# A change to a kernel

A Trainium2 kernel in raw Bass. Each change is traced through the code before it is run; then its result is given, and at the end why.

## The inputs

From the reference program:

~~~python
kernel_name = 'mk_adj_resnorm_d2_adj_r2_3b7705'
~~~

The reference program's inputs, by name, type and shape:

~~~text
x: float32 [4096, 256]
adj: int32 [4096, 4096]
L0_gnn_W_self: float32 [256, 256]
L0_gnn_b_self: float32 [256]
L0_gnn_W_nb: float32 [256, 256]
L0_gnn_b_nb: float32 [256]
L0_gnn_W_comb: float32 [512, 256]
L0_gnn_b_comb: float32 [256]
L1_gnn_WQ: float32 [256, 256]
L1_gnn_WK: float32 [256, 256]
L1_gnn_WV: float32 [256, 256]
L1_gnn_we: float32 [1, 32]
L1_gnn_be: float32 [1]
~~~

## The kernel

This version passes the check below. Parts that the changes do not touch are left out, as marked.

~~~python
from contextlib import ExitStack
import concourse.bass as bass
from concourse import mybir
ALU = mybir.AluOpType
ACT = mybir.ActivationFunctionType
F32 = mybir.dt.float32
F16 = mybir.dt.float16
I32 = mybir.dt.int32
U32 = mybir.dt.uint32
U16 = mybir.dt.uint16
BF16 = mybir.dt.bfloat16
AX_X = mybir.AxisListType.X
AX_XY = mybir.AxisListType.XY
P = 128
N = 4096
D = 256
HEADS = 8
HD = D // HEADS
TILES = N // P
KC = D // P
SCALING = HD ** -0.5
EPS = 1e-5
BIG = 1e30
CHUNKS = 8
CW = N // CHUNKS
SLOTS = 16
EB = 6
EDGES = EB * P
HALF = N // 2
SKIP = 2 * N
GT = 4
GROUPS = TILES // GT
GB = GT * EB
PT = 2
PAIRS = TILES // PT
PB = PT * EB
QW = D + HEADS
KVW = 2 * D
INFO = 2 + SLOTS
class At:
    def __init__(self, i, off, step=2):
        self.i, self.off, self.step = i, off, step
    def lin(self, a, b=0):
        c = a * self.off + b
        return c if self.i is None else self.i * (a * self.step) + c
    def back(self, n):
        return At(self.i, self.off - n, self.step)
def wait(eng, sem, value):
    if not isinstance(value, int) or value > 0:
        eng.wait_ge(sem, value)
def sparse_layer1(nc, g, dr):
    ctx = ExitStack()
    with ctx:
        def sb(name, shape, dt=F32):
            return ctx.enter_context(nc.sbuf_tensor(name, shape, dt))
        def sem(name):
            return ctx.enter_context(nc.semaphore(name))
        bank = g.bank
# ... lines 59 to 64 left out
        top = sb("p1_top", [P, GT, SLOTS])
# ... lines 66 to 71 left out
        sel = sb("p1_sel", [P, GT, EDGES], F16)
        selT = sb("p1_selT", [P, GB, P])
# ... lines 74 to 98 left out
        s_mk, s_key, s_found, s_top = sem("p1_mk_ready"), sem("p1_key_ready"), sem("p1_found_ready"), sem("p1_top_ready")
        s_deg, s_start, s_rstd, s_info, s_sel = sem("p1_deg_ready"), sem("p1_start_ready"), sem("p1_rstd"), sem("p1_info_ready"), sem("p1_sel_ready")
        s_einfo, s_ix, s_colu, s_selT = sem("p1_einfo_ready"), sem("p1_index_steps"), sem("p1_colu_ready"), sem("p1_selT_ready")
# ... lines 102 to 105 left out
        def hold(eng):
            g.hold(eng)
        iota_e = g.iota_e
        def group(a, ahead):
            if a.i is None and not 0 <= a.off + ahead < GROUPS:
                return None
            return a.back(-ahead)
        def steps(eng, step):
            for q in range(3):
                step(eng, At(None, q))
            with eng.Fori(0, (GROUPS - 4) // 2) as i:
                for half in range(2):
                    step(eng, At(i, 3 + half))
            for q in range(GROUPS - 1, GROUPS + 2):
                step(eng, At(None, q))
        with nc.Block() as block:
            def sp_group(sp, a):
                for k in range(GT):
                    wait(sp, s_mk, a.lin(GT, k + 1 - GT))
                    if a.i is not None:
                        hold(sp)
                    sp.dma_start(adjt[:, k, :], dr.adj[bass.ds(a.lin(GT * P, k * P), P), :]).then_inc(s_adj[k], 16)
            @block.sync
            def _(sp):
                sp_group(sp, At(None, 0))
                sp_group(sp, At(None, 1))
                with sp.Fori(1, GROUPS // 2) as i:
                    for half in range(2):
                        sp_group(sp, At(i, half))
            def pool_group(pool, a):
                for k in range(GT):
                    if k == 0:
                        pool.wait_ge(s_colu, a.lin(1, 1))
                    wait(pool, s_agg, a.lin(GT, k + 1 - GT))
                    if a.i is not None:
                        hold(pool)
                    for b in range(EB):
                        pool.indirect_dma_start(out=xg[:, k, b, :], out_offset=None, in_=dr.x,
                                                in_offset=bass.IndirectOffsetOnAxis(ap=colu[:, a.off % 2, k * EB + b:k * EB + b + 1], axis=0),
                                                bounds_check=N - 1, oob_is_err=False).then_inc(s_gather[k], 16)
# ... lines 146 to 161 left out
            def act_mask(act, a, k):
                act.wait_ge(s_adj[k], a.lin(16, 16))
                wait(act, s_key, a.lin(GT, k - 1))
                act.activation(mk[:, k % 2, :], adjt[:, k, :], ACT.Sign).then_inc(s_mk, 1)
            def act_means(act, a):
                for k in range(GT):
                    act.wait_ge(s_agg, a.lin(GT, (k | 1) + 1))
                    if k == 0:
                        act.wait_ge(s_colu, a.lin(1, 1))
                        wait(act, s_x1, a.lin(GT, 0))
                    act.activation(agg[:, k, :], bank[k // 2][:, (k % 2) * D:(k % 2 + 1) * D], ACT.Copy,
                                   scale=rdeg[:, a.off % 2, k:k + 1]).then_inc(s_aggsb, 1)
            def act_operands(act, a, tiles):
                for k in tiles:
                    act.wait_ge(s_T, a.lin(GT, k + 1))
                    wait(act, s_lin, a.lin(GT, k - 1))
                    act.activation(xaT[:, k % 2, :, :].rearrange("p c r -> p (c r)"), bank[2 + k % 2][:, :], ACT.Copy).then_inc(s_Tc, 1)
# ... lines 179 to 202 left out
            def act_selT(act, a):
                for j in range(GB // 8):
                    act.wait_ge(s_selps, a.lin(3, j + 1))
                    act.activation(selT[:, 8 * j:8 * j + 8, :].rearrange("p b r -> p (b r)"), bank[4 + j][:, :].bitcast(F16), ACT.Copy).then_inc(s_selT, 1)
            def act_load_x(act, a):
                act.dma_start(xt[:, a.off % 2, :, :], dr.x.rearrange("(t p) d -> p t d", p=P)[:, bass.ds(a.lin(GT), GT), :]).then_inc(s_x[a.off % 2], 16)
# ... lines 209 to 280 left out
            def pe_starts(pe, a):
                pe.wait_ge(s_deg, a.lin(1, 1))
                pe.matmul(bank[7][:, GB * INFO:GB * INFO + GT], g.below[:, :], deg_h[:, :], start=True, stop=True).then_inc(s_start, 1)
            def pe_info(pe, a):
                pe.wait_ge(s_info, a.lin(1, 1))
                pe.wait_ge(s_sel, a.lin(2, 2))
                for b in range(GB):
                    last = pe.matmul(bank[7][:, b * INFO:(b + 1) * INFO], sel[:, b // EB, (b % EB) * P:(b % EB + 1) * P],
                                     info[:, b // EB, :], start=True, stop=True)
                last.then_inc(s_einfo, 1)
            def pe_selT(pe, a):
                wait(pe, s_qkvc, a.lin(GT, -GT))
                for b in range(GB):
                    last = pe.transpose(bank[4 + b // 8][:, :].bitcast(F16)[:, (b % 8) * P:(b % 8 + 1) * P],
                                        sel[:, b // EB, (b % EB) * P:(b % EB + 1) * P], g.identh[:, :])
                    if b % 8 == 7:
                        last.then_inc(s_selps, 1)
            def pe_sums(pe, a, tiles):
                pe.wait_ge(s_selT, a.lin(3, 3))
                wait(pe, s_y, a.lin(GT, 0))
                for k in tiles:
                    pe.wait_ge(s_gather[k], a.lin(16 * EB, 16 * EB))
                    for b in range(EB):
                        last = pe.matmul(bank[k // 2][:, (k % 2) * D:(k % 2 + 1) * D], selT[:, k * EB + b, :], xg[:, k, b, :],
                                         start=(b == 0), stop=(b == EB - 1))
                    last.then_inc(s_agg, 1)
# ... lines 307 to 321 left out
            def x_count(a):
                return 16 * (a.off // 2 + 1) if a.i is None else a.i * 16 + 16 * (a.off // 2 + 1)
            def pe_linear(pe, a, k):
                pe.wait_ge(s_Tc, a.lin(GT, k + 1))
                reg = bank[k // 2][:, (k % 2) * D:(k % 2 + 1) * D]
                for c in range(2 * KC):
                    pe.matmul(reg, xaT[:, k % 2, c, :], g.w_fused[:, c, :], start=(c == 0), stop=False)
                pe.matmul(reg, g.ones[:, :], g.b_fused[:, :], start=False, stop=True).then_inc(s_lin, 1)
# ... lines 330 to 365 left out
            def _(pe):
                pe_prep(pe)
                steps(pe, pe_step)
                pe.wait_ge(s_flag, 4)
                pe.matmul(bank[7][0:1, 0:1], g.over[:, 3:4], g.ones_col[:, :], start=True, stop=True).then_inc(s_flag, 1)
            def dve_prep(dve):
                for i in range(5):
                    dve.wait_ge(s_wtr, i + 1)
                    dve.tensor_copy(g.w_t[:, i, :, :].rearrange("p c n -> p (c n)"), bank[i][:, :]).then_inc(s_wtc, 1)
                dve.wait_ge(s_fuse, 1)
                for half in range(2):
                    dve.tensor_copy(g.w_fused[:, half * KC:(half + 1) * KC, :].rearrange("p c n -> p (c n)"),
                                    bank[5 + half][:, :]).then_inc(s_fusec, 1)
                dve.tensor_copy(g.b_fused[:, :], bank[7][0:1, 0:D]).then_inc(s_fusec, 1)
                dve.tensor_copy(g.w_en[:, :, :].rearrange("p c h -> p (c h)"), bank[0][:, 0:KC * HEADS]).then_inc(s_fusec, 1)
                dve.tensor_scalar(g.be_row[:, :], g.ones[0:1, 0:HEADS], g.be_col[0:1, :], None, ALU.mult).then_inc(s_fusec, 1)
# ... lines 382 to 412 left out
            def dve_index(dve, a):
# ... lines 414 to 419 left out
                def step(j):
                    dve.wait_ge(s_ix, a.lin(n, j))
# ... lines 422 to 426 left out
                hold(dve)
                dve.tensor_reduce(deg, nz[:, :, :], AX_X, ALU.add).then_inc(s_ix, 1)
                dve_top(dve, a, GT - 1, 1)
                step(2)
                hold(dve)
                dve.tensor_copy(deg_h[:, :], deg).then_inc(s_deg, 1)
                dve.tensor_scalar(deg1[:, :], deg, 1.0, None, ALU.max).then_inc(s_ix, 1)
                dve_top(dve, a, GT - 1, 2)
                dve.wait_ge(s_top, a.lin(3 * GT, 3 * GT))
                dve.tensor_scalar(info[:, :, 2:INFO], top[:, :, :], -(1.0 + HALF), None, ALU.add).then_inc(s_info, 1)
                dve.tensor_scalar(deg_half[:, :], deg, 0.5, None, ALU.subtract).then_inc(s_ix, 1)
                step(3)
                dve.reciprocal(rdeg[:, a.off % 2, :], deg1[:, :])
# ... lines 440 to 458 left out
                dve.tensor_tensor(slotm, g.iota_s[:, :].unsqueeze(1).to_broadcast([P, GB, SLOTS]),
                                  slot_e[:, :].unsqueeze(2).to_broadcast([P, GB, SLOTS]), ALU.is_equal).then_inc(s_ix, 1)
                dve.tensor_scalar(g.shift_all[:, bass.ds(a.lin(GB), GB)], slot_e[:, :], 0.0, SLOTS - 1.0, ALU.max, ALU.min)
                step(6)
                dve.tensor_tensor(cs[:, :, :], slotm, e[:, :, 2:INFO], ALU.mult).then_inc(s_ix, 1)
                step(7)
                dve.tensor_reduce(colr[:, :], cs[:, :, :], AX_X, ALU.add).then_inc(s_ix, 1)
# ... lines 466 to 470 left out
            def dve_tail(dve, a):
# ... lines 472 to 489 left out
                dve.wait_ge(s_rstd, a.lin(1, 1))
                wait(dve, s_x1store, a.lin(16, 0))
                for k in range(GT):
                    dve.tensor_scalar(x1[:, k, :], y[:, k, :], mv[:, k, 0:1], rs[:, 2, k:k + 1], ALU.subtract, ALU.mult).then_inc(s_x1, 1)
            def dve_step(dve, a):
                here, before = group(a, 0), group(a, -2)
# ... lines 496 to 506 left out
            def dve_flag(dve):
# ... lines 508 to 520 left out
                dve.wait_ge(s_flag, 5)
                dve.tensor_scalar(g.flag[:, :], bank[7][0:1, 0:1], 1.0, None, ALU.mult).then_inc(s_flag, 1)
                dve.wait_ge(s_flag, 6)
            @block.vector
            def _(dve):
                dve.wait_ge(s_const, g.N_CONST + 2)
                steps(dve, dve_step)
                dve_flag(dve)
def sparse_layer2(nc, g, dr, m):
    bank = g.bank
    hold = g.hold
    def ring(a, j):
        return (PB // 2 * (a.off % 2) + j) % 4
    def sp_pair(sp, a, load, store):
        if load is not None:
            half = load.off % 2
            wait(sp, m.s_em, load.lin(1, -1))
            hold(sp)
            sp.dma_start(m.qt[:, half, :, :], dr.q.rearrange("(t p) d -> p t d", p=P)[:, bass.ds(load.lin(PT), PT), :]).then_inc(m.s_q[half], 16)
            wait(sp, m.s_res, load.lin(PT, -PT))
            hold(sp)
            sp.dma_start(m.x1t[:, half, :, :], dr.x1.rearrange("(t p) d -> p t d", p=P)[:, bass.ds(load.lin(PT), PT), :]).then_inc(m.s_x1[half], 16)
        if store is not None:
            sp.wait_ge(m.s_out, store.lin(PT, PT))
            hold(sp)
            sp.dma_start(dr.out.rearrange("(t p) d -> p t d", p=P)[:, bass.ds(store.lin(PT), PT), :], m.o_sb[:, :, :]).then_inc(m.s_store, 16)
    def count(a):
        c = 16 * (a.off // 2 + 1)
        return c if a.i is None else a.i * 16 + c
    def pool_gather(pool, a):
        half = a.off % 2
        pool.wait_ge(m.s_colu, a.lin(1, 1))
        wait(pool, m.s_prod, a.lin(PB // 2, -(PB // 2)))
        wait(pool, m.s_vw, a.lin(1, -1))
        hold(pool)
        for b in range(PB):
            pool.indirect_dma_start(out=m.kv[:, half, b, :], out_offset=None, in_=dr.kv,
                                    in_offset=bass.IndirectOffsetOnAxis(ap=m.colu[:, half, b:b + 1], axis=0),
                                    bounds_check=N - 1, oob_is_err=False).then_inc(m.s_gather[half], 16)
    def pool_weigh(pool, a):
        half = a.off % 2
        pool.wait_ge(m.s_w, a.lin(1, 1))
        wait(pool, m.s_o, a.lin(1, 0))
        pool.tensor_tensor(m.vw[:, :, :].rearrange("p b (h d) -> p b h d", d=HD),
                           m.kv[:, half, :, D:KVW].rearrange("p b (h d) -> p b h d", d=HD),
                           m.w[:, :, :].unsqueeze(3).to_broadcast([P, PB, HEADS, HD]), ALU.mult).then_inc(m.s_vw, 1)
    def act_sel(act, a):
        act.wait_ge(m.s_sel, a.lin(2, 2))
        wait(act, m.s_qe, a.lin(PB // 2, 0))
        act.activation(m.sel32[:, :, :], m.sel[:, a.off % 2, :, :], ACT.Copy).then_inc(m.s_sel32, 1)
    def act_selT(act, a):
        for j in range(2):
            act.wait_ge(m.s_selps, a.lin(2, j + 1))
            n = min(8, PB - 8 * j)
            act.activation(m.selT[:, a.off % 2, 8 * j:8 * j + n, :].rearrange("p b r -> p (b r)"),
                           bank[6][:, :].bitcast(F16)[:, 0:n * P], ACT.Copy).then_inc(m.s_selT, 1)
    def act_exp(act, a):
        act.wait_ge(m.s_sm, a.lin(6, 3))
        act.activation(m.att[:, :, :], m.att[:, :, :], ACT.Exp).then_inc(m.s_exp, 1)
    def act_sqrt(act, a):
        act.wait_ge(m.s_ln, a.lin(3, 3))
        act.activation(m.rs[:, 1, :], m.rs[:, 0, :], ACT.Sqrt).then_inc(m.s_sqrt, 1)
    def pe_queries(pe, a):
        half = a.off % 2
        pe.wait_ge(m.s_sel32, a.lin(1, 1))
        pe.wait_ge(m.s_q[half], count(a))
        for j in range(PB // 2):
            wait(pe, m.s_prod, a.lin(PB // 2, j - 3))
            for b in (2 * j, 2 * j + 1):
                last = pe.matmul(bank[ring(a, j)][:, (b % 2) * D:(b % 2 + 1) * D],
                                 m.sel32[:, b // EB, (b % EB) * P:(b % EB + 1) * P], m.qt[:, half, b // EB, 0:D],
                                 start=True, stop=True)
            last.then_inc(m.s_qe, 1)
    def pe_scores(pe, a):
        pe.wait_ge(m.s_rhs, a.lin(1, 1))
        pe.wait_ge(m.s_selT, a.lin(2, 2))
        for t in range(PT):
            for b in range(EB):
                last = pe.matmul(bank[4][:, t * P:(t + 1) * P], m.selT[:, a.off % 2, t * EB + b, :],
                                 m.rhs[:, t * EB + b, :], start=(b == 0), stop=(b == EB - 1))
        last.then_inc(m.s_s, 1)
    def pe_hard(pe, a):
        pe.wait_ge(m.s_hard, a.lin(1, 1))
        for b in range(PB):
            last = pe.matmul(bank[5][:, b * 2 * HEADS:(b + 1) * 2 * HEADS],
                             m.sel[:, a.off % 2, b // EB, (b % EB) * P:(b % EB + 1) * P],
                             m.hard[:, b // EB, :], start=True, stop=True)
        last.then_inc(m.s_hg, 1)
    def pe_selT(pe, a, j):
        pe.wait_ge(m.s_sel, a.lin(2, 2))
        wait(pe, m.s_selT, a.lin(2, j))
        for b in range(8 * j, min(8 * j + 8, PB)):
            last = pe.transpose(bank[6][:, :].bitcast(F16)[:, (b % 8) * P:(b % 8 + 1) * P],
                                m.sel[:, a.off % 2, b // EB, (b % EB) * P:(b % EB + 1) * P], g.identh[:, :])
        last.then_inc(m.s_selps, 1)
    def pe_sum(pe, a):
        pe.wait_ge(m.s_vw, a.lin(1, 1))
        wait(pe, m.s_res, a.lin(PT, 0))
        for t in range(PT):
            for b in range(EB):
                last = pe.matmul(bank[7][:, t * D:(t + 1) * D], m.selT[:, a.off % 2, t * EB + b, :],
                                 m.vw[:, t * EB + b, :], start=(b == 0), stop=(b == EB - 1))
        last.then_inc(m.s_o, 1)
    def dve_lists(dve, a):
        half = a.off % 2
        dve.tensor_copy(m.colu[:, half, :], g.colu_all[:, bass.ds(a.lin(PB), PB)]).then_inc(m.s_colu, 1)
        wait(dve, m.s_selT, a.lin(2, -2))
        hold(dve)
        for k in range(PT):
            last = dve.tensor_scalar(m.sel[:, half, k, :], g.iota_e[:, :], g.start_all[:, bass.ds(a.lin(PT, k), 1)],
                                     g.end_all[:, bass.ds(a.lin(PT, k), 1)], ALU.max, ALU.min)
        last.then_inc(m.s_sel, 1)
        dve.wait_ge(m.s_sel, a.lin(2, 1))
        dve.tensor_tensor(m.sel[:, half, :, :], m.sel[:, half, :, :], g.iota_e[:, :].unsqueeze(1).to_broadcast([P, PT, EDGES]),
                          ALU.is_equal).then_inc(m.s_sel, 1)
    def dve_products(dve, a):
        half = a.off % 2
        dve.wait_ge(m.s_gather[half], gathered(a))
        for j in range(PB // 2):
            dve.wait_ge(m.s_qe, a.lin(PB // 2, j + 1))
            dve.tensor_tensor(m.prod[:, 2 * j:2 * j + 2, :], bank[ring(a, j)][:, :].rearrange("p (b d) -> p b d", d=D),
                              m.kv[:, half, 2 * j:2 * j + 2, 0:D], ALU.mult).then_inc(m.s_prod, 1)
        dve.wait_ge(m.s_prod, a.lin(PB // 2, PB // 2))
        dve.tensor_reduce(m.se[:, :, :], m.prod[:, :, :].rearrange("p b (h d) -> p b h d", d=HD), AX_X, ALU.add).then_inc(m.s_se, 1)
        for k in range(PT):
            deg = g.deg_all[:, bass.ds(a.lin(PT, k), 1)]
            dve.tensor_scalar(m.past[:, 0, k, :], g.iota_s[:, :], deg, -BIG, ALU.is_ge, ALU.mult)
            dve.scalar_tensor_tensor(m.past[:, 1, k, :], g.iota_s[:, :], deg, g.two_to[:, :], ALU.is_lt, ALU.mult).then_inc(m.s_past, 1)
        dve.wait_ge(m.s_se, a.lin(1, 1))
        dve.tensor_tensor(m.rhs[:, :, :].rearrange("p b (h s) -> p b h s", h=HEADS),
                          g.slot_all[:, bass.ds(a.lin(PB), PB), :].unsqueeze(2).to_broadcast([P, PB, HEADS, SLOTS]),
                          m.se[:, :, :].unsqueeze(3).to_broadcast([P, PB, HEADS, SLOTS]), ALU.mult).then_inc(m.s_rhs, 1)
        dve.wait_ge(m.s_past, a.lin(2, 2))
        dve.tensor_tensor(m.em[:, :, :].rearrange("p t (h s) -> p t h s", h=HEADS),
                          m.past[:, 0, :, :].unsqueeze(2).to_broadcast([P, PT, HEADS, SLOTS]),
                          m.qt[:, half, :, D:QW].unsqueeze(3).to_broadcast([P, PT, HEADS, SLOTS]), ALU.add).then_inc(m.s_em, 1)
    def gathered(a):
        c = 16 * PB * (a.off // 2 + 1)
        return c if a.i is None else a.i * (16 * PB) + c
    def dve_softmax(dve, a):
        def by_head(x):
            return x.rearrange("p t (h s) -> p t h s", h=HEADS)
        def over_slots(x):
            return x.unsqueeze(3).to_broadcast([P, PT, HEADS, SLOTS])
        att = by_head(m.att[:, :, :])
        dve.wait_ge(m.s_s, a.lin(1, 1))
        dve.wait_ge(m.s_em, a.lin(1, 1))
        dve.tensor_tensor(m.att[:, :, :], bank[4][:, 0:PT * P].rearrange("p (t n) -> p t n", n=P), m.em[:, :, :], ALU.add).then_inc(m.s_sm, 1)
        dve.wait_ge(m.s_sm, a.lin(6, 1))
        dve.tensor_reduce(m.mx[:, 0, :, :], att, AX_X, ALU.max).then_inc(m.s_sm, 1)
        dve.wait_ge(m.s_sm, a.lin(6, 2))
        dve.tensor_tensor(att, att, over_slots(m.mx[:, 0, :, :]), ALU.subtract).then_inc(m.s_sm, 1)
        dve.wait_ge(m.s_exp, a.lin(1, 1))
        dve.tensor_reduce(m.mx[:, 1, :, :], att, AX_X, ALU.add).then_inc(m.s_sm, 1)
        dve.wait_ge(m.s_sm, a.lin(6, 4))
        dve.reciprocal(m.mx[:, 2, :, :], m.mx[:, 1, :, :]).then_inc(m.s_sm, 1)
        dve.wait_ge(m.s_sm, a.lin(6, 5))
        dve.tensor_tensor(att, att, over_slots(m.mx[:, 2, :, :]), ALU.mult).then_inc(m.s_sm, 1)
        dve.wait_ge(m.s_sm, a.lin(6, 6))
        dve.tensor_reduce(m.mx[:, 3, :, :], att, AX_X, ALU.max).then_inc(m.s_top, 1)
        dve.wait_ge(m.s_top, a.lin(3, 1))
        dve.tensor_tensor(by_head(m.top[:, :, :]), att, over_slots(m.mx[:, 3, :, :]), ALU.is_equal).then_inc(m.s_top, 1)
        dve.wait_ge(m.s_top, a.lin(3, 2))
        dve.tensor_tensor(by_head(m.top[:, :, :]), by_head(m.top[:, :, :]),
                          m.past[:, 1, :, :].unsqueeze(2).to_broadcast([P, PT, HEADS, SLOTS]), ALU.mult).then_inc(m.s_top, 1)
        dve.wait_ge(m.s_top, a.lin(3, 3))
        with nc.allow_low_precision("whole numbers up to 255"):
            dve.tensor_reduce(m.hard[:, :, :], m.top[:, :, :].rearrange("p t (n s) -> p t n s", s=8), AX_X, ALU.add).then_inc(m.s_hard, 1)
    def dve_weights(dve, a):
        dve.wait_ge(m.s_hg, a.lin(1, 1))
        bits = bank[5][:, 0:PB * 2 * HEADS].rearrange("p (b h n) -> p b h n", h=HEADS, n=2)
        dve.tensor_scalar(m.high[:, :, :], bits[:, :, :, 1], 256.0, None, ALU.mult).then_inc(m.s_bits, 1)
        dve.wait_ge(m.s_bits, a.lin(4, 1))
        dve.tensor_tensor(m.code[:, :, :], m.high[:, :, :], bits[:, :, :, 0], ALU.add).then_inc(m.s_bits, 1)
        dve.wait_ge(m.s_bits, a.lin(4, 2))
        dve.tensor_tensor(m.code[:, :, :], m.code[:, :, :],
                          g.shift_all[:, bass.ds(a.lin(PB), PB)].unsqueeze(2).to_broadcast([P, PB, HEADS]),
                          ALU.logical_shift_right).then_inc(m.s_bits, 1)
        dve.wait_ge(m.s_bits, a.lin(4, 3))
        dve.tensor_scalar(m.code[:, :, :], m.code[:, :, :], 1, None, ALU.bitwise_and).then_inc(m.s_bits, 1)
        wait(dve, m.s_vw, a.lin(1, 0))
        dve.wait_ge(m.s_bits, a.lin(4, 4))
        dve.tensor_copy(m.w[:, :, :], m.code[:, :, :]).then_inc(m.s_w, 1)
    def dve_norm(dve, a):
        half = a.off % 2
        dve.wait_ge(m.s_o, a.lin(1, 1))
        dve.wait_ge(m.s_x1[half], count(a))
        wait(dve, m.s_out, a.lin(PT, 0))
        for k in range(PT):
            dve.scalar_tensor_tensor(m.y[:, k, :], bank[7][:, k * D:(k + 1) * D], 1.0 / HEADS, m.x1t[:, half, k, :],
                                     ALU.mult, ALU.add).then_inc(m.s_res, 1)
        dve.wait_ge(m.s_res, a.lin(PT, PT))
        for k in range(PT):
            last = dve.bn_stats(m.stats[:, k, :], m.y[:, k, :])
        last.then_inc(m.s_ln, 1)
        dve.wait_ge(m.s_ln, a.lin(3, 1))
        hold(dve)
        for k in range(PT):
            last = dve.bn_aggr(m.mv[:, k, :], m.stats[:, k, :])
        last.then_inc(m.s_ln, 1)
        dve.wait_ge(m.s_ln, a.lin(3, 2))
        dve.tensor_scalar(m.rs[:, 0, :], m.mv[:, :, 1], EPS, None, ALU.add).then_inc(m.s_ln, 1)
    def dve_apply(dve, a):
        dve.wait_ge(m.s_sqrt, a.lin(1, 1))
        dve.reciprocal(m.rs[:, 2, :], m.rs[:, 1, :]).then_inc(m.s_rstd, 1)
        wait(dve, m.s_store, a.lin(16, 0))
        dve.wait_ge(m.s_rstd, a.lin(1, 1))
        for k in range(PT):
            dve.tensor_scalar(m.o_sb[:, k, :], m.y[:, k, :], m.mv[:, k, 0:1], m.rs[:, 2, k:k + 1], ALU.subtract, ALU.mult).then_inc(m.s_out, 1)
    def steps(eng, body):
        for q in range(2):
            body(eng, At(None, q))
        with eng.Fori(0, (PAIRS - 2) // 2) as i:
            for half in range(2):
                body(eng, At(i, 2 + half))
        for q in range(PAIRS, PAIRS + 2):
            body(eng, At(None, q))
    def there(a, back):
        if a.i is None and not 0 <= a.off - back < PAIRS:
            return None
        return a.back(back)
    def sync(sp):
        def body(sp, a):
            sp_pair(sp, a, there(a, 0), there(a, 2))
        steps(sp, body)
        sp.wait_ge(m.s_store, 16 * PAIRS)
    def gpsimd(pool):
        pool.memset(m.kv[:, :, :, :], 0.0).then_inc(m.s_kvz, 1)
        pool.wait_ge(m.s_kvz, 1)
        pool_gather(pool, At(None, 0))
        def body(pool, a):
            if (b := there(a, 1)) is not None:
                pool_weigh(pool, b)
            if (b := there(a, -1)) is not None:
                pool_gather(pool, b)
# ... lines 756 to 760 left out
        for q in range(PAIRS - 2, PAIRS + 1):
            body(pool, At(None, q))
    def scalar(act):
        act_sel(act, At(None, 0))
        act_selT(act, At(None, 0))
        def body(act, a):
            if (b := there(a, 2)) is not None:
                act_sqrt(act, b)
            if (b := there(a, -1)) is not None:
                act_sel(act, b)
                act_selT(act, b)
            if (b := there(a, 0)) is not None:
                act_exp(act, b)
        for q in range(2):
            body(act, At(None, q))
        with act.Fori(0, (PAIRS - 4) // 2) as i:
            for half in range(2):
                body(act, At(i, 2 + half))
        for q in range(PAIRS - 2, PAIRS + 2):
            body(act, At(None, q))
    def tensor(pe):
        def body(pe, a):
            if (b := there(a, 0)) is not None:
                pe_queries(pe, b)
            if (b := there(a, 1)) is not None:
                pe_sum(pe, b)
            if (b := there(a, -1)) is not None:
                pe_selT(pe, b, 0)
            if (b := there(a, 0)) is not None:
                pe_scores(pe, b)
            if (b := there(a, -1)) is not None:
                pe_selT(pe, b, 1)
            if (b := there(a, 0)) is not None:
                pe_hard(pe, b)
        pe_selT(pe, At(None, 0), 0)
        pe_selT(pe, At(None, 0), 1)
        for q in range(2):
            body(pe, At(None, q))
        with pe.Fori(0, (PAIRS - 4) // 2) as i:
            for half in range(2):
                body(pe, At(i, 2 + half))
        for q in range(PAIRS - 2, PAIRS + 1):
            body(pe, At(None, q))
    def vector(dve):
        dve_lists(dve, At(None, 0))
        def body(dve, a):
            if (b := there(a, 1)) is not None:
                dve_weights(dve, b)
            if (b := there(a, -1)) is not None:
                dve_lists(dve, b)
            if (b := there(a, 2)) is not None:
                dve_norm(dve, b)
            if (b := there(a, 0)) is not None:
                dve_products(dve, b)
            if (b := there(a, 2)) is not None:
                dve_apply(dve, b)
            if (b := there(a, 0)) is not None:
                dve_softmax(dve, b)
        for q in range(3):
            body(dve, At(None, q))
        with dve.Fori(0, (PAIRS - 4) // 2) as i:
            for half in range(2):
                body(dve, At(i, 3 + half))
        for q in range(PAIRS - 1, PAIRS + 2):
            body(dve, At(None, q))
    return dict(sync=sync, gpsimd=gpsimd, scalar=scalar, tensor=tensor, vector=vector)
def dense_layers(nc, g, dr, m):
    def agg_sync(sp):
        sp.dma_start(m.x_all[:, :, :], dr.x.rearrange("(t p) d -> p t d", p=P)).then_inc(m.s_xall, 16)
        with sp.Fori(0, TILES) as t:
            sp.dma_start(m.adjt[:, :], dr.adj[bass.ds(t * P, P), :]).then_inc(m.s_adj, 16)
            sp.wait_ge(m.s_aggs, t + 1)
            g.hold(sp)
            sp.dma_start(dr.agg[bass.ds(t * P, P), :], m.agg_sb[:, :]).then_inc(m.s_aggst, 16)
            sp.wait_ge(m.s_aggst, t * 16 + 16)
            g.hold(sp)
    def agg_vector(dve):
        with dve.Fori(0, TILES) as t:
            dve.wait_ge(m.s_adj, t * 16 + 16)
            dve.tensor_scalar(m.mask[:, :], m.adjt[:, :], 0.0, None, ALU.is_gt).then_inc(m.s_mask, 1)
            dve.wait_ge(m.s_mask, t + 1)
            dve.tensor_reduce(m.deg[:, 0:1], m.mask[:, :], AX_X, ALU.add).then_inc(m.s_deg, 1)
            dve.wait_ge(m.s_deg, t * 3 + 1)
            dve.tensor_scalar(m.deg[:, 1:2], m.deg[:, 0:1], 1.0, None, ALU.max).then_inc(m.s_deg, 1)
            dve.wait_ge(m.s_deg, t * 3 + 2)
            dve.reciprocal(m.deg[:, 2:3], m.deg[:, 1:2]).then_inc(m.s_deg, 1)
            for b in range(4):
                dve.wait_ge(m.s_mT, t * 4 + (b + 1))
# ... lines 849 to 851 left out
            dve.wait_ge(m.s_deg, t * 3 + 3)
            dve.tensor_scalar(m.agg_sb[:, :], g.bank[4][:, 0:D], m.deg[:, 2:3], None, ALU.mult).then_inc(m.s_aggs, 1)
    def agg_tensor(pe):
        pe.wait_ge(m.s_xall, 16)
# ... lines 856 to 904 left out
    def tail_vector(dve):
        with dve.Fori(0, TILES) as t:
# ... lines 907 to 919 left out
            dve.wait_ge(m.s_sq, t * 2 + 2)
            dve.tensor_scalar(m.x1[:, :], m.y[:, :], m.st[:, 6:7], m.st[:, 10:11], ALU.subtract, ALU.mult).then_inc(m.s_x1, 1)
            dve.wait_ge(m.s_x1T, t + 1)
            dve.tensor_copy(m.x1T[:, :, :].rearrange("p c r -> p (c r)"), g.bank[2][:, 0:D]).then_inc(m.s_x1Tc, 1)
# ... lines 924 to 926 left out
    def tail_scalar(act):
        with act.Fori(0, TILES) as t:
            act.wait_ge(m.s_ln, t * 4 + 4)
            act.activation(m.st[:, 9:10], m.st[:, 8:9], ACT.Sqrt).then_inc(m.s_sq, 1)
# ... lines 931 to 1005 left out
    def att_scalar(act):
        with act.Fori(0, HEADS) as h:
            with act.Fori(0, TILES) as t:
                n = h * TILES + t
                act.wait_ge(m.s_smx, n * 6 + 2)
                act.activation(m.sc[:, :], m.sc[:, :], ACT.Exp, bias=m.sm[:, 0:1], accum_out=m.sm[:, 1:2]).then_inc(m.s_exp, 1)
    def fin_sync(sp):
        with sp.Fori(0, TILES) as t:
            sp.dma_start(m.xa[:, 0, :], dr.x1[bass.ds(t * P, P), :]).then_inc(m.s_fl, 16)
            sp.dma_start(m.xa[:, 1, :], dr.att[bass.ds(t * P, P), :]).then_inc(m.s_fl, 16)
            sp.wait_ge(m.s_fy, t + 1)
            g.hold(sp)
            sp.dma_start(dr.out[bass.ds(t * P, P), :], m.x1[:, :]).then_inc(m.s_fst, 16)
            sp.wait_ge(m.s_fst, t * 16 + 16)
            g.hold(sp)
# ... lines 1021 to 1035 left out
    def fin_scalar(act):
        with act.Fori(0, TILES) as t:
            act.wait_ge(m.s_fln, t * 4 + 4)
            act.activation(m.st[:, 9:10], m.st[:, 8:9], ACT.Sqrt).then_inc(m.s_fsq, 1)
    def sync(sp):
        agg_sync(sp)
        tail_sync(sp)
        att_sync(sp)
        fin_sync(sp)
    def tensor(pe):
        agg_tensor(pe)
        tail_tensor(pe)
        att_tensor(pe)
    def vector(dve):
        agg_vector(dve)
        tail_vector(dve)
        att_vector(dve)
        fin_vector(dve)
    def scalar(act):
        tail_scalar(act)
        att_scalar(act)
        fin_scalar(act)
# ... lines 1058 to 1060 left out
def gnn_kernel(nc, x, adj, W_self, b_self, W_nb, b_nb, W_comb, b_comb, WQ, WK, WV, we, be, out):
    ctx = ExitStack()
    with ctx:
        def dram(name, shape):
            return nc.dram_tensor(name, shape, F32, kind="Internal").ap()
# ... lines 1066 to 1069 left out
        dr.agg, dr.qT, dr.kT, dr.v, dr.att = (dram("agg_d", [N, D]), dram("qT_d", [D, N]), dram("kT_d", [D, N]),
                                              dram("v_d", [N, D]), dram("att_d", [N, D]))
        def sb(stack, name, shape, dt=F32):
            return stack.enter_context(nc.sbuf_tensor(name, shape, dt))
        def sem(name):
            return ctx.enter_context(nc.semaphore(name))
# ... lines 1076 to 1078 left out
        g.identh = sb(ctx, "g_identh", [P, P], F16)
        g.two_to = sb(ctx, "g_two_to", [P, SLOTS])
# ... lines 1081 to 1084 left out
        g.iota_s = sb(ctx, "g_iota_s", [P, SLOTS])
# ... lines 1086 to 1097 left out
        g.deg_all = sb(ctx, "g_deg_all", [P, TILES])
# ... lines 1099 to 1106 left out
        g.bank = [ctx.enter_context(nc.psum_tensor(f"bank{i}", [P, 512], F32)) for i in range(8)]
        g.held = {}
        def hold(eng):
            name = str(eng.engine)
            if name not in g.held:
                g.held[name] = ctx.enter_context(nc.semaphore(f"held{len(g.held)}"))
            eng.sem_inc(g.held[name], 1)
        g.hold = hold
        g.N_CONST = 15 + SLOTS
        def constants(pool, s_const):
            pool.memset(g.ident[:, :], 0.0).then_inc(s_const, 1)
            pool.memset(g.identb[:, :], 0.0).then_inc(s_const, 1)
            pool.memset(g.identh[:, :], 0.0).then_inc(s_const, 1)
            for s in range(SLOTS):
                pool.memset(g.two_to[:, s:s + 1], float(1 << (s % 8))).then_inc(s_const, 1)
            pool.memset(g.below[:, :], 1.0).then_inc(s_const, 1)
            pool.memset(g.ones[:, :], 1.0).then_inc(s_const, 1)
            pool.memset(g.ones_col[:, :], 1.0).then_inc(s_const, 1)
            pool.memset(g.we_heads[:, :, :], 0.0).then_inc(s_const, 1)
            pool.wait_ge(s_const, 7 + SLOTS)
            for eye in (g.ident, g.identb, g.identh):
                pool.affine_select(out=eye[:, :], in_=eye[:, :], compare_op=ALU.not_equal, fill=1.0, base=0,
# ... lines 1129 to 1132 left out
            pool.iota(g.iota_e[:, :], [[1, EDGES]], base=0, channel_multiplier=0, **loose).then_inc(s_const, 1)
            pool.iota(g.iota_s[:, :], [[1, SLOTS]], base=0, channel_multiplier=0, **loose).then_inc(s_const, 1)
            pool.iota(g.iota_r1[:, :], [[1, P]], base=1, channel_multiplier=0, **loose).then_inc(s_const, 1)
            pool.iota(g.edge_no[:, :], [[0, GT], [P, EB]], base=0, channel_multiplier=1, **loose).then_inc(s_const, 1)
        g.constants = constants
        sparse_layer1(nc, g, dr)
        m = Names()
        with ExitStack() as stack:
# ... lines 1141 to 1145 left out
            m.sel = sb(stack, "p2_sel", [P, 2, PT, EDGES], F16)
            m.sel32 = sb(stack, "p2_sel32", [P, PT, EDGES])
            m.selT = sb(stack, "p2_selT", [P, 2, PB, P])
            m.prod = sb(stack, "p2_prod", [P, PB, D])
            m.se = sb(stack, "p2_se", [P, PB, HEADS])
            m.rhs = sb(stack, "p2_rhs", [P, PB, P])
            m.past = sb(stack, "p2_past", [P, 2, PT, SLOTS])
            m.em = sb(stack, "p2_em", [P, PT, P])
            m.att = sb(stack, "p2_att", [P, PT, P])
            m.mx = sb(stack, "p2_mx", [P, 4, PT, HEADS])
            m.top = sb(stack, "p2_top", [P, PT, P])
            m.hard = sb(stack, "p2_hard", [P, PT, 2 * HEADS], F16)
            m.high = sb(stack, "p2_high", [P, PB, HEADS])
# ... lines 1159 to 1166 left out
        m.s_res = sem("p2_res")
# ... lines 1168 to 1174 left out
        m.s_o = sem("p2_o")
        m.s_sel = sem("p2_sel")
        m.s_sel32 = sem("p2_sel32")
        m.s_selT = sem("p2_selT")
# ... lines 1179 to 1188 left out
        m.s_past = sem("p2_past")
        m.s_top = sem("p2_top")
# ... lines 1191 to 1193 left out
        m.s_q, m.s_x1, m.s_gather = ([ctx.enter_context(nc.semaphore(f"p2_{n}{half}")) for half in range(2)]
# ... lines 1195 to 1243 left out
        d.s_o = sem("d_o")
# ... lines 1245 to 1262 left out
            def either(eng, part):
                over = eng.value_load(g.flag[0:1, 0:1], min_val=0, max_val=3)
                with eng.If(over > 0):
                    if slow[part] is not None:
                        slow[part](eng)
                with eng.Else():
                    fast[part](eng)
            @block.sync
            def _(sp):
                either(sp, "sync")
            @block.gpsimd
            def _(pool):
                either(pool, "gpsimd")
            @block.scalar
            def _(act):
                either(act, "scalar")
            @block.tensor
            def _(pe):
                either(pe, "tensor")
            @block.vector
            def _(dve):
                either(dve, "vector")
_INS = ['x', 'adj', 'L0_gnn_W_self', 'L0_gnn_b_self', 'L0_gnn_W_nb', 'L0_gnn_b_nb', 'L0_gnn_W_comb', 'L0_gnn_b_comb',
        'L1_gnn_WQ', 'L1_gnn_WK', 'L1_gnn_WV', 'L1_gnn_we', 'L1_gnn_be']
def kernel(**inputs):
# ... lines 1288 to 1293 left out
    for name in _INS:
        a = _np.ascontiguousarray(inputs[name])
        arrays[f"in_{name}"] = a
        args.append(nc.dram_tensor(f"in_{name}", a.shape, _mybir.dt.from_np(a.dtype), kind="ExternalInput").ap())
    args.append(nc.dram_tensor("out_0", (N, D), _mybir.dt.float32, kind="ExternalOutput").ap())
# ... lines 1299 to 1301 left out
~~~

## The check

Each version is built for the chip and then run in the instruction-level simulator with its race detector on. The run must end, and the outputs must be finite and agree with the reference within bounds. A version can fail by a data race, a semaphore race, a deadlock, NaN or inf, wrong values, a read of memory that it has not written, or a refusal by the build. The simulator fills memory that was never written with NaN and refuses most reads of bytes that still belong to an earlier tile.

## Change 1, to the kernel above

~~~diff
--- before.py
+++ after.py
@@ -560,7 +560,7 @@
     def pool_weigh(pool, a):
         half = a.off % 2
         pool.wait_ge(m.s_w, a.lin(1, 1))
-        wait(pool, m.s_o, a.lin(1, 0))
+        wait(pool, m.s_o, a.lin(PT, 0))
         pool.tensor_tensor(m.vw[:, :, :].rearrange("p b (h d) -> p b h d", d=HD),
                            m.kv[:, half, :, D:KVW].rearrange("p b (h d) -> p b h d", d=HD),
                            m.w[:, :, :].unsqueeze(3).to_broadcast([P, PB, HEADS, HD]), ALU.mult).then_inc(m.s_vw, 1)
@@ -569,11 +569,10 @@
         wait(act, m.s_qe, a.lin(PB // 2, 0))
         act.activation(m.sel32[:, :, :], m.sel[:, a.off % 2, :, :], ACT.Copy).then_inc(m.s_sel32, 1)
     def act_selT(act, a):
-        for j in range(2):
+        for j in range(PT):
             act.wait_ge(m.s_selps, a.lin(2, j + 1))
-            n = min(8, PB - 8 * j)
-            act.activation(m.selT[:, a.off % 2, 8 * j:8 * j + n, :].rearrange("p b r -> p (b r)"),
-                           bank[6][:, :].bitcast(F16)[:, 0:n * P], ACT.Copy).then_inc(m.s_selT, 1)
+            act.activation(m.selT[:, a.off % 2, EB * j:EB * (j + 1), :].rearrange("p b r -> p (b r)"),
+                           bank[6][:, :].bitcast(F16)[:, 0:EB * P], ACT.Copy).then_inc(m.s_selT, 1)
     def act_exp(act, a):
         act.wait_ge(m.s_sm, a.lin(6, 3))
         act.activation(m.att[:, :, :], m.att[:, :, :], ACT.Exp).then_inc(m.s_exp, 1)
@@ -609,21 +608,23 @@
     def pe_selT(pe, a, j):
         pe.wait_ge(m.s_sel, a.lin(2, 2))
         wait(pe, m.s_selT, a.lin(2, j))
-        for b in range(8 * j, min(8 * j + 8, PB)):
-            last = pe.transpose(bank[6][:, :].bitcast(F16)[:, (b % 8) * P:(b % 8 + 1) * P],
-                                m.sel[:, a.off % 2, b // EB, (b % EB) * P:(b % EB + 1) * P], g.identh[:, :])
+        for b in range(EB):
+            last = pe.transpose(bank[6][:, :].bitcast(F16)[:, b * P:(b + 1) * P],
+                                m.sel[:, a.off % 2, j, b * P:(b + 1) * P], g.identh[:, :])
         last.then_inc(m.s_selps, 1)
-    def pe_sum(pe, a):
+    def pe_sum(pe, a, tiles):
         pe.wait_ge(m.s_vw, a.lin(1, 1))
         wait(pe, m.s_res, a.lin(PT, 0))
-        for t in range(PT):
+        for t in tiles:
             for b in range(EB):
                 last = pe.matmul(bank[7][:, t * D:(t + 1) * D], m.selT[:, a.off % 2, t * EB + b, :],
                                  m.vw[:, t * EB + b, :], start=(b == 0), stop=(b == EB - 1))
-        last.then_inc(m.s_o, 1)
-    def dve_lists(dve, a):
+            last.then_inc(m.s_o, 1)
+    def dve_indices(dve, a):
         half = a.off % 2
         dve.tensor_copy(m.colu[:, half, :], g.colu_all[:, bass.ds(a.lin(PB), PB)]).then_inc(m.s_colu, 1)
+    def dve_sel(dve, a):
+        half = a.off % 2
         wait(dve, m.s_selT, a.lin(2, -2))
         hold(dve)
         for k in range(PT):
@@ -642,26 +643,21 @@
                               m.kv[:, half, 2 * j:2 * j + 2, 0:D], ALU.mult).then_inc(m.s_prod, 1)
         dve.wait_ge(m.s_prod, a.lin(PB // 2, PB // 2))
         dve.tensor_reduce(m.se[:, :, :], m.prod[:, :, :].rearrange("p b (h d) -> p b h d", d=HD), AX_X, ALU.add).then_inc(m.s_se, 1)
-        for k in range(PT):
-            deg = g.deg_all[:, bass.ds(a.lin(PT, k), 1)]
-            dve.tensor_scalar(m.past[:, 0, k, :], g.iota_s[:, :], deg, -BIG, ALU.is_ge, ALU.mult)
-            dve.scalar_tensor_tensor(m.past[:, 1, k, :], g.iota_s[:, :], deg, g.two_to[:, :], ALU.is_lt, ALU.mult).then_inc(m.s_past, 1)
         dve.wait_ge(m.s_se, a.lin(1, 1))
         dve.tensor_tensor(m.rhs[:, :, :].rearrange("p b (h s) -> p b h s", h=HEADS),
                           g.slot_all[:, bass.ds(a.lin(PB), PB), :].unsqueeze(2).to_broadcast([P, PB, HEADS, SLOTS]),
                           m.se[:, :, :].unsqueeze(3).to_broadcast([P, PB, HEADS, SLOTS]), ALU.mult).then_inc(m.s_rhs, 1)
-        dve.wait_ge(m.s_past, a.lin(2, 2))
         dve.tensor_tensor(m.em[:, :, :].rearrange("p t (h s) -> p t h s", h=HEADS),
-                          m.past[:, 0, :, :].unsqueeze(2).to_broadcast([P, PT, HEADS, SLOTS]),
+                          m.past[:, bass.ds(a.lin(PT), PT), :].unsqueeze(2).to_broadcast([P, PT, HEADS, SLOTS]),
                           m.qt[:, half, :, D:QW].unsqueeze(3).to_broadcast([P, PT, HEADS, SLOTS]), ALU.add).then_inc(m.s_em, 1)
     def gathered(a):
         c = 16 * PB * (a.off // 2 + 1)
         return c if a.i is None else a.i * (16 * PB) + c
-    def dve_softmax(dve, a):
-        def by_head(x):
-            return x.rearrange("p t (h s) -> p t h s", h=HEADS)
-        def over_slots(x):
-            return x.unsqueeze(3).to_broadcast([P, PT, HEADS, SLOTS])
+    def by_head(x):
+        return x.rearrange("p t (h s) -> p t h s", h=HEADS)
+    def over_slots(x):
+        return x.unsqueeze(3).to_broadcast([P, PT, HEADS, SLOTS])
+    def dve_exponent(dve, a):
         att = by_head(m.att[:, :, :])
         dve.wait_ge(m.s_s, a.lin(1, 1))
         dve.wait_ge(m.s_em, a.lin(1, 1))
@@ -670,6 +666,8 @@
         dve.tensor_reduce(m.mx[:, 0, :, :], att, AX_X, ALU.max).then_inc(m.s_sm, 1)
         dve.wait_ge(m.s_sm, a.lin(6, 2))
         dve.tensor_tensor(att, att, over_slots(m.mx[:, 0, :, :]), ALU.subtract).then_inc(m.s_sm, 1)
+    def dve_choice(dve, a):
+        att = by_head(m.att[:, :, :])
         dve.wait_ge(m.s_exp, a.lin(1, 1))
         dve.tensor_reduce(m.mx[:, 1, :, :], att, AX_X, ALU.add).then_inc(m.s_sm, 1)
         dve.wait_ge(m.s_sm, a.lin(6, 4))
@@ -681,8 +679,8 @@
         dve.wait_ge(m.s_top, a.lin(3, 1))
         dve.tensor_tensor(by_head(m.top[:, :, :]), att, over_slots(m.mx[:, 3, :, :]), ALU.is_equal).then_inc(m.s_top, 1)
         dve.wait_ge(m.s_top, a.lin(3, 2))
-        dve.tensor_tensor(by_head(m.top[:, :, :]), by_head(m.top[:, :, :]),
-                          m.past[:, 1, :, :].unsqueeze(2).to_broadcast([P, PT, HEADS, SLOTS]), ALU.mult).then_inc(m.s_top, 1)
+        slots = m.top[:, :, :].rearrange("p t (h s) -> p (t h) s", s=SLOTS)
+        dve.tensor_tensor(slots, slots, g.two_to[:, :].unsqueeze(1).to_broadcast([P, PT * HEADS, SLOTS]), ALU.mult).then_inc(m.s_top, 1)
         dve.wait_ge(m.s_top, a.lin(3, 3))
         with nc.allow_low_precision("whole numbers up to 255"):
             dve.tensor_reduce(m.hard[:, :, :], m.top[:, :, :].rearrange("p t (n s) -> p t n s", s=8), AX_X, ALU.add).then_inc(m.s_hard, 1)
@@ -703,7 +701,7 @@
         dve.tensor_copy(m.w[:, :, :], m.code[:, :, :]).then_inc(m.s_w, 1)
     def dve_norm(dve, a):
         half = a.off % 2
-        dve.wait_ge(m.s_o, a.lin(1, 1))
+        dve.wait_ge(m.s_o, a.lin(PT, PT))
         dve.wait_ge(m.s_x1[half], count(a))
         wait(dve, m.s_out, a.lin(PT, 0))
         for k in range(PT):
@@ -764,13 +762,13 @@
         act_sel(act, At(None, 0))
         act_selT(act, At(None, 0))
         def body(act, a):
-            if (b := there(a, 2)) is not None:
-                act_sqrt(act, b)
+            if (b := there(a, 0)) is not None:
+                act_exp(act, b)
             if (b := there(a, -1)) is not None:
                 act_sel(act, b)
                 act_selT(act, b)
-            if (b := there(a, 0)) is not None:
-                act_exp(act, b)
+            if (b := there(a, 2)) is not None:
+                act_sqrt(act, b)
         for q in range(2):
             body(act, At(None, q))
         with act.Fori(0, (PAIRS - 4) // 2) as i:
@@ -780,20 +778,23 @@
             body(act, At(None, q))
     def tensor(pe):
         def body(pe, a):
+            if (b := there(a, 1)) is not None:
+                pe_sum(pe, b, (0,))
             if (b := there(a, 0)) is not None:
-                pe_queries(pe, b)
-            if (b := there(a, 1)) is not None:
-                pe_sum(pe, b)
+                pe_scores(pe, b)
             if (b := there(a, -1)) is not None:
                 pe_selT(pe, b, 0)
-            if (b := there(a, 0)) is not None:
-                pe_scores(pe, b)
+            if (b := there(a, 1)) is not None:
+                pe_sum(pe, b, (1,))
             if (b := there(a, -1)) is not None:
                 pe_selT(pe, b, 1)
             if (b := there(a, 0)) is not None:
                 pe_hard(pe, b)
+            if (b := there(a, -1)) is not None:
+                pe_queries(pe, b)
         pe_selT(pe, At(None, 0), 0)
         pe_selT(pe, At(None, 0), 1)
+        pe_queries(pe, At(None, 0))
         for q in range(2):
             body(pe, At(None, q))
         with pe.Fori(0, (PAIRS - 4) // 2) as i:
@@ -802,26 +803,37 @@
         for q in range(PAIRS - 2, PAIRS + 1):
             body(pe, At(None, q))
     def vector(dve):
-        dve_lists(dve, At(None, 0))
+        dve.tensor_tensor(m.past[:, :, :], g.iota_s[:, :].unsqueeze(1).to_broadcast([P, TILES, SLOTS]),
+                          g.deg_all[:, :].unsqueeze(2).to_broadcast([P, TILES, SLOTS]), ALU.is_ge).then_inc(m.s_past, 1)
+        dve_indices(dve, At(None, 0))
+        dve_indices(dve, At(None, 1))
+        dve_sel(dve, At(None, 0))
+        dve.wait_ge(m.s_past, 1)
+        dve.tensor_scalar(m.past[:, :, :], m.past[:, :, :], -BIG, None, ALU.mult).then_inc(m.s_past, 1)
+        dve.wait_ge(m.s_past, 2)
         def body(dve, a):
-            if (b := there(a, 1)) is not None:
-                dve_weights(dve, b)
+            if (b := there(a, 0)) is not None:
+                dve_products(dve, b)
             if (b := there(a, -1)) is not None:
-                dve_lists(dve, b)
+                dve_sel(dve, b)
+            if (b := there(a, 0)) is not None:
+                dve_exponent(dve, b)
             if (b := there(a, 2)) is not None:
                 dve_norm(dve, b)
             if (b := there(a, 0)) is not None:
-                dve_products(dve, b)
+                dve_choice(dve, b)
             if (b := there(a, 2)) is not None:
                 dve_apply(dve, b)
+            if (b := there(a, -2)) is not None:
+                dve_indices(dve, b)
             if (b := there(a, 0)) is not None:
-                dve_softmax(dve, b)
+                dve_weights(dve, b)
         for q in range(3):
             body(dve, At(None, q))
-        with dve.Fori(0, (PAIRS - 4) // 2) as i:
+        with dve.Fori(0, (PAIRS - 5) // 2) as i:
             for half in range(2):
                 body(dve, At(i, 3 + half))
-        for q in range(PAIRS - 1, PAIRS + 2):
+        for q in range(3 + (PAIRS - 5) // 2 * 2, PAIRS + 2):
             body(dve, At(None, q))
     return dict(sync=sync, gpsimd=gpsimd, scalar=scalar, tensor=tensor, vector=vector)
 def dense_layers(nc, g, dr, m):
@@ -1149,7 +1161,7 @@
             m.prod = sb(stack, "p2_prod", [P, PB, D])
             m.se = sb(stack, "p2_se", [P, PB, HEADS])
             m.rhs = sb(stack, "p2_rhs", [P, PB, P])
-            m.past = sb(stack, "p2_past", [P, 2, PT, SLOTS])
+            m.past = sb(stack, "p2_past", [P, TILES, SLOTS])
             m.em = sb(stack, "p2_em", [P, PT, P])
             m.att = sb(stack, "p2_att", [P, PT, P])
             m.mx = sb(stack, "p2_mx", [P, 4, PT, HEADS])
~~~

### Trace

1. The diff, in order.
   - `pool_weigh`: the wait on `m.s_o` changes from `a.lin(1, 0)` to `a.lin(PT, 0)`.
   - `act_selT` and `pe_selT`: bank 6 is split 6+6 blocks instead of 8+4, one half per tile.
   - `pe_sum` takes `tiles` and increments `s_o` once per tile (bank 7, `selT`, `vw`).
   - `dve_lists` is split into `dve_indices` (`colu`, `s_colu`) and `dve_sel` (`sel`, `s_sel`).
   - `dve_products`: the per-pair `past` build and its `s_past` wait go; `em` reads a slice of a whole `past`.
   - `dve_softmax` is split into `dve_exponent` and `dve_choice`; the `top` multiply uses `g.two_to`.
   - `dve_norm` waits for `s_o` at `a.lin(PT, PT)`.
   - The bodies in `scalar`, `tensor` and `vector` are reordered; `pe_queries` runs one pair ahead; the vector prologue and loop bounds change.
   - `m.past` becomes `[P, TILES, SLOTS]`.

   Constants: PAIRS = 16, PT = 2, EB = 6, PB = 12.

2. `s_o` counts. Each pair now adds 2. For pair 0, `pool_weigh` has no wait; for pair 1 it waits for 2, for pair 15 for 30. Each value means that every earlier sum has finished with `vw`. `dve_norm` waits for 2, 4, ..., 32, so both tiles of bank 7 are complete before it reads. These counts agree.

3. Is `selT` overwritten while a sum still reads it? `act_selT(a+1)` writes the half that pair a-1 used. Its j=0 copy covers blocks 0..5 after `pe_selT(a+1, 0)`, which follows `pe_sum(a-1, (0,))` on TensorE. Its j=1 copy covers blocks 6..11 after `pe_selT(a+1, 1)`, which follows `pe_sum(a-1, (1,))`. The Trainium skill's tensor engine page says matmuls start and complete in program order, so the transpose's increment covers those sums. Six fp16 blocks are 1536 bytes, inside the 2048-byte bank. The halves match.

4. Bank 7 with split groups. Tile 0 writes columns 0..255 and completes its group before tile 1's `start=True`. The PSUM page says that flag clears bits over the bank, not data. Tile 0 adds nothing further, so its sum survives. In between, TensorE uses banks 4 and 6 only.

5. Query banks. Query n = 6a + j uses bank n mod 4 and waits for `s_prod` at n-3, which is product n-4. For a=0, j=4 goes to bank 0 and waits for 1; for a=1, j=0 is n=6, bank 2, and waits for 3. `act_sel(1)` waits for `s_qe` at 6, so `sel32` is free. Moving the queries ahead does not break the ring.

6. `sel` and `colu` reuse. `dve_sel(a+1)` waits for `s_selT` at 2a, hence transposes through pair a-1. The hard gather of a-1 was awaited by `dve_weights(a-1)` at the end of the previous vector body, and the `sel32` copy through `s_qe`. `dve_indices(a+2)` rewrites the `colu` half of pair a after `dve_products(a)` awaited its gathers. Closed by the waits of the same engine.

7. `past`. The prologue compares, waits for `s_past` 1, scales, waits for 2. The first `em` comes later on the same engine, and the slice `bass.ds(a.lin(PT), PT)` spans tiles 0..1 up to 30..31. Its size grows from 256 to 2048 bytes per partition, small. Dropping the `is_lt` factor leaves empty slots at probability 0 after `Exp` in rows that have an edge, so they do not equal the maximum; rows without edges have no edge to gather their bits.

8. Loop counts for `vector`: q = 0, 1, 2; then `Fori(0, 5)` covers 3..12; then `range(13, 18)`. All of 0..17 are visited once. In the loop the largest off is 4 with i=4, so a=12 and indices 14 exist. At q=13, `dve_indices(15)` is the last.

9. Can the new order close a cycle? First trips:
   - DVE body 0: `dve_products(0)`, `dve_sel(1)`, `dve_exponent(0)`, no norm (`there(a, 2)` is None), `dve_choice(0)`, `dve_indices(2)`, `dve_weights(0)`.
   - PE prologue and body 0: selT(0), queries(0), then `pe_scores(0)`, selT(1, 0), selT(1, 1), `pe_hard(0)`, `pe_queries(1)`. ACT supplies sel32 and selT for pair 0, then exp(0), sel(1), selT(1). These advance.
   - Body 1: PE runs `pe_sum(0, (0,))` with `s_vw` at 1 and no `s_res` wait, since `a.lin(PT, 0)` is 0. It then runs scores(1), and so on. DVE again has no norm, because `there` gives 1 - 2 = -1. Pair 1 proceeds through `dve_weights(1)` and PE reaches `pe_queries(2)`. The x1 load of pair 1 waits for `s_res` at 0, so SP also passes.

10. Body 2. PE starts with `pe_sum(pe, b, (0,))` for pair 1. It executes `wait(pe, m.s_res, a.lin(PT, 0))` with value 2. `s_res` is incremented only in `dve_norm`, so `dve_norm(0)` must have run. In the new vector body 2 the order is `dve_products(2)`, `dve_sel(3)`, `dve_exponent(2)`, then `dve_norm(0)`. `dve_exponent(2)` executes `dve.wait_ge(m.s_s, a.lin(1, 1))` with value 3. The third `s_s` increment comes from `pe_scores(2)`, which on PE stands after `pe_sum(1, (0,))`.

11. Is there an escape? `s_s` is incremented only in `pe_scores`, once per pair, so it stands at 2. `s_res` stands at 0, since vector bodies 0 and 1 ran no norm. Both engines take their waits in program order, and neither can reach the instruction the other needs. Before the change, the vector body ran `dve_norm(0)` before `dve_products(2)` and `dve_softmax(2)`, so PE was released. The cycle recurs for every a ≥ 2: PE wants norm(a-2), DVE wants scores(a).

12. Partly hidden code: lines 756 to 760 of `gpsimd` are left out, but Pool neither increments `s_res` nor `s_s` in any printed helper. The slow branch through `dense_layers` avoids layer 2's fast code; the flag decision is in `dve_flag`, partly left out. The fast branch is what the sparse kernel is built for.

13. Weighing. The buffer reuse and counts checked above close on explicit waits or engine order. The cycle in steps 10 and 11 is independent of timing: PE should stop at `s_res` ≥ 2, DVE at `s_s` ≥ 3, and the other engines behind them. No race was found in the first two bodies that would be met before. The forecast is a deadlock in pair step 2 of layer 2.

Verdict before the run: it deadlocks (chance of passing: 3 in 100).

### Result

The version deadlocked.

~~~text
DeadlockException: Deadlock detected!
simulate(): machine quiescent with 30 timeline(s) still parked — deadlock:
  Core 0: DVE waits for PE, PE waits for DVE.
  The program has branches, so an instruction said to be still to come may never run.
  Core 0: DVE is stuck at I-5476 (EventSemaphore, just before kernel.py:664): p2_s (Sem173) is 2 and must be >= 3. PE I-4745 (Matmult, kernel.py:598) would add 1, but comes 19 instructions after I-4722, where PE is stuck; 3 more instructions would add to it.
  Core 0: PE is stuck at I-4722 (Matmult, kernel.py:620): p2_res (Sem155) is 0 and must be >= 2. DVE I-5484 (TensorScalarPtr, kernel.py:708) would add 1, but comes 5 instructions after I-5476, wh
~~~

## Trying a fix

Steps 10 and 11 found this fault. DVE at kernel.py:664 sees `p2_s` at 2 and needs 3; PE at kernel.py:620 sees `p2_res` at 0 and needs 2. Issuing `pe_scores` before `pe_sum(pe, b, (0,))` breaks the cycle and keeps `dve_norm` between exponent and choice.

~~~diff
--- before.py
+++ after.py
@@ -779,8 +779,8 @@
     def tensor(pe):
         def body(pe, a):
+            if (b := there(a, 0)) is not None:
+                pe_scores(pe, b)
             if (b := there(a, 1)) is not None:
                 pe_sum(pe, b, (0,))
-            if (b := there(a, 0)) is not None:
-                pe_scores(pe, b)
             if (b := there(a, -1)) is not None:
                 pe_selT(pe, b, 0)
~~~

Scores of pair a need only `s_rhs` and `s_selT`, both supplied without `dve_norm(a-2)`, so the exponent passes and the norm releases the sum. Both sums still precede the transposes whose copies overwrite their `selT` half, and bank 4 is apart from bank 7. `dve_weights(a)` still follows the sum's `s_vw` wait through `s_hg`. Remaining risks are a race in code that never ran after pair step 2, or the left-out lines; a pass is likely. Chance of passing: 84 in 100.

The patched version passed the check.

The run confirms that the patched order ends with agreeing outputs and no race reported; it was not run on a chip. The patch cures the cycle by removing one of its two program-order edges: the scores of a pair no longer stand behind the sum's wait on PE. It gives up the tile-0 sum ahead of the scores of the next pair: that sum now follows `pe_scores`. Moving `dve_norm` ahead of `dve_exponent` on DVE is another place to mend; no run tested it.

## Why change 1 failed

Each engine blocks in its own program order, so two waits deadlock when each one's increment stands behind the other; the rule comes from the code and the message. Before the change, `dve_norm(0)` preceded `dve_products(2)` and the softmax, so the same bank 7 wait was released. A chip would hang too (not run): the Trainium skill's page on debugging hangs lists unsatisfiable semaphore waits as a cause.

The trace in hindsight. The forecast was right, and steps 10 and 11 decided it. Step 12 rested partly on left-out lines of `gpsimd` and `dve_flag`; the message settles that the fast branch ran and that the cycle is between DVE and PE alone. The first run stopped in body 2, so it did not settle the buffer and bank checks in steps 3 to 7. The patched version ran through all pairs and passed, which agrees with those checks for its own order.

To carry over. When a software-pipelined body is reordered, walk the first body in which all stages are live and check that the waits close no cycle: a wait's increment may sit behind a wait on another engine, but not behind one that itself needs, directly or through further engines, an increment behind the first wait. Here that meant a single PSUM bank whose release had moved behind a wait for scores that PE issued only after the next sum into that bank.
